# Final combine and store of the second expert pass: separate landing buffers for the last two batches, and half-batch adds and stores

A Trainium2 kernel in raw Bass, reviewed for correctness before it was run.

## The reference

~~~python
import numpy as np
import jax
import jax.numpy as jnp
def _softmax(x, axis=-1):
    return jax.nn.softmax(x, axis=axis)
def _gelu(x):
    return jax.nn.gelu(x, approximate=True)
def _silu(x):
    return jax.nn.silu(x)
def _sigmoid(x):
    return jax.nn.sigmoid(x)
def _layernorm(x, axis=-1, eps=1e-05):
    m = jnp.mean(x, axis=axis, keepdims=True)
    v = jnp.var(x, axis=axis, keepdims=True)
    return (x - m) / jnp.sqrt(v + eps)
def _scatter_add(tgt, idx, src, axis=0):
    return tgt.at[idx].add(src)
def _segment_sum(src, seg, n):
    return jax.ops.segment_sum(src, seg, n)
kernel_name = 'mk_macaron_d1_jaxref_r8_598669'
def setup_inputs(seed: int=0):
    np.random.seed(seed)
    _w = jnp.asarray
    def _L0_attn_setup():
        import jax, jax.numpy as jnp
        import numpy as np
        B_SZ, L, H, P = (4, 512, 128, 128)
        R_MIN, R_MAX, MAX_PHASE = (0.0, 1.0, 6.28)
        key = jax.random.key(seed)
        ks = jax.random.split(key, 8)
        inputs = jax.random.normal(ks[0], (B_SZ, L, H), dtype=jnp.float32)
        u1 = jax.random.uniform(ks[1], (P,))
        nu = -0.5 * jnp.log(u1 * (R_MAX ** 2 - R_MIN ** 2) + R_MIN ** 2)
        nu_log = jnp.log(nu)
        u2 = jax.random.uniform(ks[2], (P,))
        theta_log = jnp.log(MAX_PHASE * u2)
        B_re = jax.random.normal(ks[3], (P, H)) * jnp.sqrt(0.5 / P)
        B_im = jax.random.normal(ks[4], (P, H)) * jnp.sqrt(0.5 / P)
        C_re = jax.random.normal(ks[5], (H, P)) * jnp.sqrt(1.0 / H)
        C_im = jax.random.normal(ks[6], (H, P)) * jnp.sqrt(1.0 / H)
        D = jax.random.normal(ks[7], (H,))
        diag_lambda = jnp.exp(-jnp.exp(nu_log) + 1j * jnp.exp(theta_log))
        gamma_log = jnp.log(jnp.sqrt(1.0 - jnp.abs(diag_lambda) ** 2))
        return {'inputs': inputs, 'nu_log': nu_log.astype(jnp.float32), 'theta_log': theta_log.astype(jnp.float32), 'B_re': B_re.astype(jnp.float32), 'B_im': B_im.astype(jnp.float32), 'C_re': C_re.astype(jnp.float32), 'C_im': C_im.astype(jnp.float32), 'D': D.astype(jnp.float32), 'gamma_log': gamma_log.astype(jnp.float32)}
    _L0_attn_in = _L0_attn_setup()
    def _L0_ffn_setup():
        import jax, jax.numpy as jnp
        import numpy as np
        DIM = 128
        HIDDEN = 512
        N_EXPERTS = 8
        K = 2
        TEMP = 1.0
        def _expert_ffn(xf, wa, ba, wb, bb):
            h = xf @ wa.T + ba
            h1, h2 = jnp.split(h, 2, axis=-1)
            h = jax.nn.silu(h1) * h2
            return h @ wb.T + bb
        key = jax.random.key(seed)
        ks = jax.random.split(key, 7)
        s = 0.02
        x = jax.random.normal(ks[0], (4, 256, DIM), dtype=jnp.float32)
        router_w = jax.random.normal(ks[1], (N_EXPERTS, DIM), dtype=jnp.float32) * s
        router_b = jnp.zeros((N_EXPERTS,), dtype=jnp.float32)
        w1 = jax.random.normal(ks[2], (N_EXPERTS, 2 * HIDDEN, DIM), dtype=jnp.float32) * s
        b1 = jnp.zeros((N_EXPERTS, 2 * HIDDEN), dtype=jnp.float32)
        w2 = jax.random.normal(ks[3], (N_EXPERTS, DIM, HIDDEN), dtype=jnp.float32) * s
        b2 = jnp.zeros((N_EXPERTS, DIM), dtype=jnp.float32)
        return {'x': x, 'router_w': router_w, 'router_b': router_b, 'w1': w1, 'b1': b1, 'w2': w2, 'b2': b2}
    _L0_ffn_in = _L0_ffn_setup()
    _d = {'L0_attn_inputs': _L0_attn_in['inputs'], 'L0_attn_nu_log': _L0_attn_in['nu_log'], 'L0_attn_theta_log': _L0_attn_in['theta_log'], 'L0_attn_B_re': _L0_attn_in['B_re'], 'L0_attn_B_im': _L0_attn_in['B_im'], 'L0_attn_C_re': _L0_attn_in['C_re'], 'L0_attn_C_im': _L0_attn_in['C_im'], 'L0_attn_D': _L0_attn_in['D'], 'L0_attn_gamma_log': _L0_attn_in['gamma_log'], 'L0_ffn_router_w': _L0_ffn_in['router_w'], 'L0_ffn_router_b': _L0_ffn_in['router_b'], 'L0_ffn_w1': _L0_ffn_in['w1'], 'L0_ffn_b1': _L0_ffn_in['b1'], 'L0_ffn_w2': _L0_ffn_in['w2'], 'L0_ffn_b2': _L0_ffn_in['b2']}
    _x0 = _d['L0_attn_inputs']
    _d['L0_attn_inputs'] = jax.random.normal(jax.random.fold_in(jax.random.key(seed), 1), (4, 1024, 128), dtype=_x0.dtype)
    del _x0
    return _d
def reference(L0_attn_inputs, L0_attn_nu_log, L0_attn_theta_log, L0_attn_B_re, L0_attn_B_im, L0_attn_C_re, L0_attn_C_im, L0_attn_D, L0_attn_gamma_log, L0_ffn_router_w, L0_ffn_router_b, L0_ffn_w1, L0_ffn_b1, L0_ffn_w2, L0_ffn_b2):
    def _L0_attn_ref(inputs, nu_log, theta_log, B_re, B_im, C_re, C_im, D, gamma_log):
        import jax, jax.numpy as jnp
        import numpy as np
        B_SZ, L, H, P = (4, 512, 128, 128)
        R_MIN, R_MAX, MAX_PHASE = (0.0, 1.0, 6.28)
        batch_size, input_length, _ = inputs.shape
        Lambda = jnp.exp(-jnp.exp(nu_log) + 1j * jnp.exp(theta_log))
        Bmat = B_re + 1j * B_im
        Cmat = C_re + 1j * C_im
        gamma = jnp.exp(gamma_log)
        B_norm = Bmat * gamma[:, None]
        def apply_step(elem_i, elem_j):
            a_i, bu_i = elem_i
            a_j, bu_j = elem_j
            return (a_j * a_i, a_j * bu_i + bu_j)
        Ls = jnp.broadcast_to(Lambda, (batch_size, input_length, Lambda.shape[0]))
        Bu = jnp.einsum('ph,blh->blp', B_norm, inputs.astype(B_norm.dtype))
        _, xs = jax.lax.associative_scan(apply_step, (Ls, Bu), axis=1)
        Cx = jnp.einsum('hp,blp->blh', Cmat, xs).real
        Du = D * inputs
        return Cx + Du
    def _L0_ffn_ref(x, router_w, router_b, w1, b1, w2, b2):
        import jax, jax.numpy as jnp
        import numpy as np
        DIM = 128
        HIDDEN = 512
        N_EXPERTS = 8
        K = 2
        TEMP = 1.0
        def _expert_ffn(xf, wa, ba, wb, bb):
            h = xf @ wa.T + ba
            h1, h2 = jnp.split(h, 2, axis=-1)
            h = jax.nn.silu(h1) * h2
            return h @ wb.T + bb
        b, t, d = x.shape
        logits = (x @ router_w.T + router_b) / TEMP
        topk_val, topk_idx = jax.lax.top_k(logits, K)
        weights = jax.nn.softmax(topk_val, axis=-1)
        xf = x.reshape(-1, d)
        outs = jax.vmap(_expert_ffn, in_axes=(None, 0, 0, 0, 0))(xf, w1, b1, w2, b2)
        outs = jnp.transpose(outs, (1, 0, 2))
        idx = topk_idx.reshape(-1, K)
        gathered = jnp.take_along_axis(outs, idx[:, :, None], axis=1)
        combined = (gathered * weights.reshape(-1, K, 1)).sum(axis=1)
        return combined.reshape(b, t, d)
    x = L0_attn_inputs
    x = x + 0.5 * _L0_ffn_ref(_layernorm(x, axis=-1), L0_ffn_router_w, L0_ffn_router_b, L0_ffn_w1, L0_ffn_b1, L0_ffn_w2, L0_ffn_b2)
    x = x + _L0_attn_ref(_layernorm(x, axis=-1), L0_attn_nu_log, L0_attn_theta_log, L0_attn_B_re, L0_attn_B_im, L0_attn_C_re, L0_attn_C_im, L0_attn_D, L0_attn_gamma_log)
    x = x + 0.5 * _L0_ffn_ref(_layernorm(x, axis=-1), L0_ffn_router_w, L0_ffn_router_b, L0_ffn_w1, L0_ffn_b1, L0_ffn_w2, L0_ffn_b2)
    return x
_drawn_inputs = setup_inputs
def setup_inputs(seed=0):
    import zlib
    import numpy as np
    out = dict(_drawn_inputs(seed))
    spreads = {'L0_ffn_router_b': (0.0, 0.355), 'L0_ffn_b1': (0.0, 0.8), 'L0_ffn_b2': (0.0, 0.1)}
    factors = {'L0_ffn_w1': 8.0, 'L0_ffn_w2': 8.0}
    for name, (base, spread) in spreads.items():
        noise = np.random.default_rng([zlib.crc32(name.encode()), seed]).standard_normal(out[name].shape)
        drawn = base * np.exp(spread * noise) if base else spread * noise
        out[name] = jnp.asarray(drawn.astype(out[name].dtype))
    for name, factor in factors.items():
        out[name] = (out[name] * factor).astype(out[name].dtype)
    return out
~~~

## The kernel before

This version passed the check below.

Parts that the change does not touch are left out, as marked.

~~~python
from contextlib import ExitStack
import concourse.bass as bass
from concourse import mybir
FP32 = mybir.dt.float32
FP16 = mybir.dt.float16
I32 = mybir.dt.int32
ACT = mybir.ActivationFunctionType
ALU = mybir.AluOpType
AX = mybir.AxisListType.X
P = 128
BATCH, SEQ = 4, 1024
TOK = BATCH * SEQ
GT = SEQ // P
NE, HID, TOPK = 8, 512, 2
HB = HID // P
SLOT = 256
NTILE = TOPK * TOK // SLOT + NE - 1
REG = TOK + SLOT
ROWW = P + 2
WS = 16.0
OUTSIDE = 1 << 20
BIG = 3.0e38
TWO_PI = 6.283185307179586
PI = 3.14159274
LOG2_E, LN2_HIGH, LN2_LOW = 1.4426950408889634, 0.693359375, -2.12194440e-4
TWO_PI_PARTS = (6.28125, 0.0019350051879882812, 3.0199159819e-7)
EPS = 1e-5
BUFS = 2
STEP = 4
PEEL = 6
H0, H1 = 1, 1 + (NTILE - PEEL) // STEP
REST = PEEL + (H1 - H0) * STEP
HALF = SEQ // 2
CHUNK = 4
NC = SEQ // CHUNK
CQ = GT // CHUNK
TURNS = SEQ.bit_length() - 1
def macaron_block(nc, x, nu_log, theta_log, b_re, b_im, c_re_t, c_im_t, d_vec, gamma_log,
                  router_t, router_b, w1_t, b1_t, w2_t, b2, out):
    ctx = ExitStack()
    with ctx:
        def sb(name, shape, dt=FP32):
            return ctx.enter_context(nc.sbuf_tensor(name, shape, dt))
        def sem(name):
            return ctx.enter_context(nc.semaphore(name))
        rows_dram = [nc.dram_tensor(f"rows{f}", [NE * REG + SLOT, ROWW], FP32, kind="Internal").ap() for f in range(2)]
        y_dram = [nc.dram_tensor(f"y{f}", [TOPK * TOK, P], FP32, kind="Internal").ap() for f in range(2)]
        xres = sb("xres", [P, BATCH, GT, P])
        yin = sb("yin", [P, 2, TOPK, GT, P])
        xn = sb("xn", [P, 2, GT, P])
        xnt = sb("xnt", [P, 3, SEQ])
        rows = sb("rows", [P, TOPK, BATCH, GT, ROWW])
        bn = sb("bn", [P, GT, 6])
        mv = sb("mv", [P, 2, GT, 2])
# ... lines 55 to 73 left out
        rev_f = sb("rev_f", [P, 2 * NE + NTILE])
        dest_i = sb("dest_i", [P, TOPK, BATCH, GT], I32)
        lg = sb("lg", [P, GT, NE])
        m1 = sb("m1", [P, GT])
# ... lines 78 to 87 left out
        den = sb("den", [P, GT])
        wk = sb("wk", [P, TOPK, GT])
        slotf = sb("slotf", [P, GT, NE])
        slot1 = sb("slot1", [P, GT])
        slot_i = sb("slot_i", [P, TOPK, 2, BATCH, GT], I32)
        cnt = sb("cnt", [P, NE])
        cnt_i = sb("cnt_i", [P, NE], I32)
        ntile = sb("ntile", [P, NE])
        upto = sb("upto", [P, NE])
        ones8 = sb("ones8", [P, NE])
        unused = sb("unused", [P, 4])
        base8 = sb("base8", [P, NE])
        toff = sb("toff", [P, NTILE])
        tex = sb("tex", [P, NTILE])
        toff_i = sb("toff_i", [P, 2, NTILE], I32)
        tex_i = sb("tex_i", [P, 2, NTILE], I32)
        pad_i = sb("pad_i", [P, 2, NE], I32)
        padrow = sb("padrow", [P, 2, ROWW])
        xt = sb("xt", [P, STEP, 2, ROWW])
        dest = sb("dest", [P, STEP, 2], I32)
        weight = sb("weight", [P, STEP, 2])
        xt_t = sb("xt_t", [P, BUFS, 2, SLOT], FP16)
        gate = sb("gate", [P, HB, SLOT])
        act = sb("act", [P, HB, SLOT])
        yout = sb("yout", [P, STEP, 2, P])
        b_pow = sb("b_pow", [P, 2, CHUNK, P])
        bt_pow = sb("bt_pow", [P, 2, CHUNK, P])
        c_pow = sb("c_pow", [P, 2, CHUNK + 1, P])
        k_lag = sb("k_lag", [P, CHUNK, P])
        diag_d = sb("diag_d", [P, P])
        vec = sb("vec", [P, 4])
        lam = sb("lam", [P, 4])
        double = sb("double", [P, TURNS])
        trig = sb("trig", [P, 8, TURNS])
        turns_i = sb("turns_i", [P, TURNS], I32)
        ex = sb("ex", [P, 3, 4])
        ex_i = sb("ex_i", [P, 2, 4], I32)
        radius = sb("radius", [P, 3])
        power = sb("power", [P, 4, CHUNK])
        ctab = sb("ctab", [P, NC])
        stab = sb("stab", [P, NC])
        states = sb("states", [P, 2, 2, NC + 1])
        b2b = yin[0:2, 0, :, :, :].rearrange("p k t d -> p k (t d)")
        b2h = yin[0:2, 1, :, :, :].rearrange("p k t d -> p k (t d)").bitcast(FP16)
        ge_hi, ge_lo = [b[:, :, :].rearrange("p j s -> p (j s)")[:, 0:NTILE * NE].rearrange("p (t e) -> p t e", e=NE)
                        for b in (gate, act)]
        gate_flat, act_flat = [b[:, :, :].rearrange("p j s -> p (j s)") for b in (gate, act)]
        rot = [gate_flat[:, i * NC:(i + 1) * NC] for i in range(4)]
        yre, yim = [act_flat[:, i * NC:(i + 1) * NC] for i in range(2)]
        scaled = [b[:, i * P:(i + 1) * P] for b in (gate_flat, act_flat) for i in range(2 * HID // P)]
        acth = sb("acth", [P, BUFS, HB, SLOT], FP16)
        actl = sb("actl", [P, BUFS, HB, SLOT], FP16)
        bank = [ctx.enter_context(nc.psum_tensor(f"bank{i}", [P, 512], FP32)) for i in range(8)]
        up_ps, y_ps, t_ps = bank[0:4], bank[4:6], bank[6:8]
        rows16 = rows[:, :, :, :, 0:P].bitcast(FP16)
        xt16 = xt[:, :, :, 0:P].bitcast(FP16)
        logit_ps, rank_ps = bank[2], bank[3]
        t16 = [t[:, :].bitcast(FP16) for t in t_ps]
        s_xin = [sem(f"s_xin{g}") for g in range(BATCH)]
        s_small = sem("s_small")
        s_w = [sem(f"s_w{i}") for i in range(2)]
        s_pool = sem("s_pool")
        s_b2 = sem("s_b2")
        s_const = sem("s_const")
        s_ones = sem("s_ones")
        s_wh = sem("s_wh")
        s_wl = sem("s_wl")
        s_b1u = sem("s_b1u")
        s_rstd = sem("s_rstd")
        s_xn = sem("s_xn")
        s_tr = sem("s_tr")
        s_xnt = sem("s_xnt")
        s_hi = sem("s_hi")
        s_low = sem("s_low")
        s_logit = sem("s_logit")
        s_lg = sem("s_lg")
        s_dif = sem("s_dif")
        s_edif = sem("s_edif")
        s_oh = sem("s_oh")
        s_rank = sem("s_rank")
        s_slot = sem("s_slot")
        s_sent = sem("s_sent")
        s_cnt = sem("s_cnt")
        s_tab = sem("s_tab")
        s_pad = sem("s_pad")
        s_chain = sem("s_chain")
        s_xt = [sem(f"s_xt{i}") for i in range(STEP)]
        s_t = sem("s_t")
        s_xtt = sem("s_xtt")
        s_dest = sem("s_dest")
        s_bias = [sem(f"s_bias{i}") for i in range(STEP)]
        s_up = [sem(f"s_up{j}") for j in range(HB)]
        s_gate = [sem(f"s_gate{j}") for j in range(HB)]
        s_act = [sem(f"s_act{j}") for j in range(HB)]
        s_acth = [sem(f"s_acth{i}") for i in range(2)]
        s_actl = [sem(f"s_actl{i}") for i in range(2)]
        s_down = sem("s_down")
        s_yout = sem("s_yout")
        s_ygo = sem("s_ygo")
        s_xgo = sem("s_xgo")
        s_ysent = [sem(f"s_ysent{i}") for i in range(STEP)]
        s_yin = [[sem(f"s_yin{i}_{k}") for k in range(TOPK)] for i in range(2)]
        s_x1 = sem("s_x1")
        s_row = sem("s_row")
        s_bpow = sem("s_bpow")
        s_btr = sem("s_btr")
        s_bt = sem("s_bt")
        s_bu = sem("s_bu")
        s_bud = sem("s_bud")
        s_prod = sem("s_prod")
        s_cx = sem("s_cx")
        s_x2 = sem("s_x2")
        s_x3 = sem("s_x3")
        s_out = sem("s_out")
        order = [("ffn", 0, g) for g in range(BATCH)]
        order += [("lru", 0, 0), ("lru", 0, 1)]
        for g in range(BATCH):
            order += [("ffn", 1, g)] + ([("lru", 0, g + 2)] if g + 2 < BATCH else [])
        number = {inst: n for n, inst in enumerate(order)}
        def xnt_of(n):
            kind, f, g = order[n]
            return g % 2 if kind == "lru" else 2
        def sent_before(f, tile):
            count = lambda n: (n - tile % STEP + STEP - 1) // STEP
            return f * count(NTILE) + count(tile)
        def added(n):
            return s_x1, n + 1
        def wait(eng, semaphore, value):
            if not (isinstance(value, int) and value <= 0):
                eng.wait_ge(semaphore, value)
        def expert_tiles(eng, f, tile):
            def peeled(t):
                tile(t, t, lambda u: f * NTILE + t + u, lambda u, each: each * sent_before(f, t + u))
            for t in range(PEEL):
                peeled(t)
            with eng.Fori(H0, H1) as h:
                made = {}
                def value(step, const):
                    if (step, const) not in made:
                        made[step, const] = eng.snap(h * step + const)
                    return made[step, const]
                for t in range(PEEL, PEEL + STEP):
                    tile(t, value(STEP, t - STEP), lambda u: value(STEP, f * NTILE + t + u - STEP),
                         lambda u, each: value(each, each * (sent_before(f, t + u) - 1)))
            for t in range(REST, NTILE):
                peeled(t)
        block = ctx.enter_context(nc.Block())
        @block.sync
        def _(sp):
            small = [(rwt[:, :], router_t), (rbb[:, :], router_b.partition_broadcast(P)),
                     (b1g[:, :, :], b1_t), (b2b[:, 0, :], b2.partition_broadcast(2)),
                     (b_pow[:, 0, 0, :], b_re), (b_pow[:, 1, 0, :], b_im), (c_pow[:, 0, 0, :], c_re_t), (c_pow[:, 1, 0, :], c_im_t),
                     (vec[:, 0:1], nu_log), (vec[:, 1:2], theta_log), (vec[:, 3:4], d_vec), (vec[:, 2:3], gamma_log)]
            for g in range(BATCH):
                for c in range(2):
                    ts = slice(c * GT // 2, (c + 1) * GT // 2)
                    sp.dma_start(xres[:, g, ts, :], x[g].rearrange("(p t) d -> p t d", p=P)[:, ts, :])\
                        .then_inc(s_xin[g], 16)
                if g == 0:
                    for dst, src in small:
                        sp.dma_start(dst, src).then_inc(s_small, 16)
            for e in range(NE):
                if e >= 2:
                    sp.wait_ge(s_wl, 2 * (e - 1))
                sp.dma_start(wst[:, e % 2, 0:2 * HID], w1_t[:, e, :]).then_inc(s_w[e % 2], 16)
                sp.dma_start(wst[:, e % 2, 2 * HID:], w2_t[:, e, :]).then_inc(s_w[e % 2], 16)
            for f in range(2):
                sp.wait_ge(s_tab, f + 1)
                for e in range(NE):
                    row0 = sp.value_load(pad_i[0:1, f, e:e + 1], min_val=0, max_val=NE * REG - SLOT)
                    sp.dma_start(rows_dram[f][bass.ds(row0, SLOT), :].rearrange("(p r) w -> p r w", r=2),
                                 padrow[:, :, :]).then_inc(s_pad, 16)
                sp.dma_start(rows_dram[f][NE * REG:NE * REG + SLOT, :].rearrange("(p r) w -> p r w", r=2),
                             padrow[:, :, :]).then_inc(s_pad, 16)
                def load(t, s, n, dma):
                    row0 = sp.value_load(toff_i[0:1, f, bass.ds(s, 1)], min_val=0, max_val=NE * REG)
                    if t == 0:
                        sp.wait_ge(s_pad, 16 * (NE + 1) * (f + 1))
                        sp.wait_ge(s_sent, 16 * TOPK * BATCH * GT * (f + 1))
                    wait(sp, s_t, n(1 - STEP))
                    wait(sp, s_dest, n(1 - STEP))
                    sp.dma_start(xt[:, t % STEP, :, :],
                                 rows_dram[f][bass.ds(row0, SLOT), :].rearrange("(p r) w -> p r w", r=2))\
                        .then_inc(s_xt[t % STEP], 16)
                    expert = sp.value_load(tex_i[0:1, f, bass.ds(s, 1)], min_val=0, max_val=NE - 1)
                    wait(sp, s_act[HB - 1], n(1 - STEP))
                    sp.dma_start(bias[:, t % STEP, :].unsqueeze(1), b1g[:, bass.ds(expert, 1), :])\
                        .then_inc(s_bias[t % STEP], 16)
                sp.wait_ge(s_b1u, 1)
                expert_tiles(sp, f, load)
                for t in range(NTILE - STEP, NTILE):
                    sp.wait_ge(s_ysent[t % STEP], 32 * (sent_before(f, t) + 1))
                for g in range(BATCH):
                    n = f * BATCH + g
                    if n >= 2:
                        sp.wait_ge(*added(n - 2))
                    for k in range(TOPK):
                        sp.dma_start(yin[:, n % 2, k, :, :],
                                     y_dram[f].rearrange("(k b p t) d -> k b p t d", k=TOPK, b=BATCH, p=P)[k, g])\
                            .then_inc(s_yin[n % 2][k], 16)
            for g in range(BATCH):
                sp.wait_ge(*added(BATCH + g))
                sp.dma_start(out[g].rearrange("(p t) d -> p t d", p=P), xres[:, g, :, :]).then_inc(s_out, 16)
            sp.wait_ge(s_out, 16 * BATCH)
        @block.gpsimd
        def _(pool):
            pool.memset(ident[:, :], 0.0).then_inc(s_pool, 1)
            pool.memset(before[:, :], 1.0).then_inc(s_pool, 1)
            pool.iota(rev_i[:, 0:NE], pattern=[[-1, NE]], base=NE, channel_multiplier=0).then_inc(s_pool, 1)
            pool.iota(rev_i[:, NE:2 * NE], pattern=[[REG, NE]], base=0, channel_multiplier=0).then_inc(s_pool, 1)
            pool.iota(rev_i[:, 2 * NE:], pattern=[[1, NTILE]], base=0, channel_multiplier=0).then_inc(s_pool, 1)
            pool.iota(dest_i[:, :, :, :], pattern=[[TOK, TOPK], [SEQ, BATCH], [1, GT]], base=0,
                      channel_multiplier=GT).then_inc(s_pool, 1)
            pool.wait_ge(s_pool, 2)
            pool.affine_select(out=ident[:, :], in_=ident[:, :], compare_op=ALU.not_equal, fill=1.0, base=0,
                               pattern=[[-1, P]], channel_multiplier=1).then_inc(s_pool, 1)
            pool.affine_select(out=before[:, :], in_=before[:, :], compare_op=ALU.is_gt, fill=0.0, base=0,
                               pattern=[[1, P]], channel_multiplier=-1).then_inc(s_pool, 1)
            pool.memset(ones16[:, :], 1.0).then_inc(s_pool, 1)
            for m in range(TURNS):
                ins = pool.memset(double[:, m:m + 1], float(1 << m))
            ins.then_inc(s_pool, 1)
            def send_rows(f, g):
                pool.wait_ge(s_slot, f * BATCH + g + 1)
                for k in range(TOPK):
                    if k > 0:
                        pool.wait_ge(s_row, f * BATCH + g + 1)
                    for t in range(GT):
                        pool.indirect_dma_start(
                            out=rows_dram[f], out_offset=bass.IndirectOffsetOnAxis(ap=slot_i[:, k, f, g, t:t + 1], axis=0),
                            in_=rows[:, k, g, t, :], in_offset=None).then_inc(s_sent, 16)
            last_row = pool.to_reg(TOPK * TOK - 1)
            def take_meta(t, n, dma):
                pool.wait_ge(s_xt[t % STEP], dma(STEP, 16))
                wait(pool, s_ysent[t % STEP], dma(0, 32))
                pool.sem_inc(s_xgo, 1)
                pool.tensor_copy(dest[:, t % STEP, :], xt[:, t % STEP, :, P])
                pool.tensor_copy(weight[:, t % STEP, :], xt[:, t % STEP, :, P + 1]).then_inc(s_dest, 1)
            def send_y(f, t, n):
                pool.wait_ge(s_yout, n(1))
                pool.sem_inc(s_ygo, 1)
                for r in range(2):
# ... lines 330 to 344 left out
        def _(act_e):
            def normalise(n):
# ... lines 347 to 353 left out
                for t in range(GT):
                    ins = nc.scalar.activation(xn[:, n % 2, t, :], xres[:, g, t, :], ACT.Identity,
                                               scale=rstd[:, n % 2, t:t + 1], bias=shift[:, n % 2, t:t + 1])
                    if t % 4 == 3:
# ... lines 358 to 367 left out
            def high_part(f, g):
                n = number["ffn", f, g]
                act_e.wait_ge(s_xn, 2 * n + 2)
                if f > 0:
                    act_e.wait_ge(s_sent, 16 * TOPK * BATCH * GT)
                nc.scalar.copy(rows16[:, 0, g, :, 0:P], xn[:, n % 2, :, :]).then_inc(s_hi, 1)
            def rows_of(f, g):
# ... lines 375 to 457 left out
        def _(dve):
            count = [0]
            def link(ins):
                count[0] += 1
                ins.then_inc(s_chain, 1)
                dve.wait_ge(s_chain, count[0])
            V = nc.vector
            def over_e(a):
                return a.unsqueeze(2).to_broadcast([P, GT, NE])
            def over_t(a):
                return a.unsqueeze(1).to_broadcast([P, GT, NE])
            V.memset(ones8[:, :], 1.0).then_inc(s_ones, 1)
            V.memset(seen[:, :, 0, :], 0.0)
            link(V.memset(padrow[:, :, :], 0.0))
            link(V.memset(b2p[:, :], 0.0))
            link(V.memset(padrow[:, :, P:P + 1], float(OUTSIDE)))
            dve.wait_ge(s_pool, 9)
            V.tensor_copy(ident16[:, :], ident[:, :]).then_inc(s_const, 1)
            link(V.tensor_copy(rev_f[:, :], rev_i[:, :]))
            for k in range(TOPK):
                for g in range(BATCH):
                    ins = V.tensor_copy(rows[:, k, g, :, P:P + 1],
                                        dest_i[:, k, g, :].unsqueeze(2))
            link(ins)
            def measure(n):
                kind, f, g = order[n]
                for t in range(GT):
                    ins = V.bn_stats(bn[:, t, :], xres[:, g, t, :])
                link(ins)
                for t in range(GT):
                    ins = V.bn_aggr(mv[:, n % 2, t, :], bn[:, t, :])
                link(ins)
            def scales(n, count):
                if n + count > 2:
                    dve.wait_ge(s_xn, 2 * (n + count - 2))
                of = slice(n % 2, n % 2 + count)
                r, r_i, half_i = rstd[:, of, :], rstd[:, of, :].bitcast(I32), guess_i[:, of, :]
                v, square, minus_half_v = [newton[:, i, of, :] for i in range(3)]
# ... lines 496 to 508 left out
            def row_parts(f, g):
                n = number["ffn", f, g]
                dve.wait_ge(s_hi, f * BATCH + g + 1)
                V.tensor_tensor(rows16[:, 0, g, :, P:2 * P], xn[:, n % 2, :, :], rows16[:, 0, g, :, 0:P],
                                ALU.subtract).then_inc(s_low, 1)
# ... lines 514 to 519 left out
            def choose(f, g):
                q = f * BATCH + g
                dve.wait_ge(s_logit, q + 1)
                link(V.tensor_tensor(lg[:, :, :], logit_ps[:, 0:GT * NE].rearrange("p (t e) -> p t e", e=NE),
                                     over_t(rbb[:, :]), ALU.add))
# ... lines 525 to 530 left out
                V.tensor_tensor(oh[:, q % 2, :, :], oh1[:, :, :], oh2[:, :, :], ALU.add).then_inc(s_oh, 1)
                dve.wait_ge(s_oh, q + 1)
                link(V.tensor_reduce(seen1[:, :], oh[:, q % 2, :, :].rearrange("p t e -> p e t"), AX, ALU.add))
                V.tensor_tensor(seen[:, f, g + 1, :], seen[:, f, g, :], seen1[:, :], ALU.add).then_inc(s_lg, 1)
            def weights_and_slots(f, g):
                q = f * BATCH + g
                dve.wait_ge(s_edif, q + 1)
                link(V.tensor_scalar(den[:, :], edif[:, q % 2, :], 1.0, 2.0 * WS * WS, ALU.add, ALU.mult))
                link(V.reciprocal(wk[:, 0, :], den[:, :]))
                link(V.tensor_tensor(wk[:, 1, :], wk[:, 0, :], edif[:, q % 2, :], ALU.mult))
                for k in range(TOPK):
                    link(V.tensor_copy(rows[:, k, g, :, P + 1:P + 2], wk[:, k, :].unsqueeze(2)))
                dve.wait_ge(s_rank, q + 1)
                link(V.tensor_tensor(slotf[:, :, :], rank_ps[:, 0:GT * NE].rearrange("p (t e) -> p t e", e=NE),
                                     over_t(rev_f[:, NE:2 * NE]), ALU.add))
# ... lines 546 to 552 left out
            def tile_table(f):
                dve.wait_ge(s_cnt, f + 1)
                link(V.tensor_copy(cnt[:, :], rank_ps[:, 128:128 + NE]))
                link(V.tensor_scalar(cnt_i[:, :], cnt[:, :], float(SLOT - 1), None, ALU.add))
# ... lines 557 to 561 left out
                def grid(a):
                    return a.unsqueeze(1).to_broadcast([P, NTILE, NE])
                link(V.tensor_tensor(ge_hi[:, :, :], tiles.unsqueeze(2).to_broadcast([P, NTILE, NE]),
                                     grid(upto[:, :]), ALU.is_ge))
# ... lines 566 to 579 left out
                link(V.tensor_tensor(toff_i[:, f, :], toff[:, :], ge_lo[:, :, 0], ALU.add))
                V.tensor_scalar(tex_i[:, f, :], tex[:, :], float(NE - 1), None, ALU.min).then_inc(s_tab, 1)
                dve.wait_ge(s_tab, f + 1)
            def weight_low(e):
                for i, (hi, lo, a, b) in enumerate(((w1h, w1l, 0, 2 * HID), (w2h, w2l, 2 * HID, 2 * HID + HB * P))):
                    w = b - a
                    dve.wait_ge(s_wh, 2 * e + i + 1)
                    V.scalar_tensor_tensor(lo[:, e * w:(e + 1) * w], wst[:, e % 2, a:b], WS, hi[:, e * w:(e + 1) * w],
                                           ALU.mult, ALU.subtract).then_inc(s_wl, 1)
# ... lines 589 to 593 left out
            def exponential(dst, src, w):
                t, k, acc = [ex[:, i, 0:w] for i in range(3)]
                k_i, two_k = [ex_i[:, i, 0:w] for i in range(2)]
                link(V.tensor_scalar(t, src, -87.0, 88.0, ALU.max, ALU.min))
                link(V.tensor_scalar(k_i, t, LOG2_E, None, ALU.mult))
                link(V.tensor_copy(k, k_i))
# ... lines 600 to 620 left out
            def turns_of_angle():
                dve.wait_ge(s_pool, 10)
                link(V.tensor_scalar(angle, double[:, :], lam[:, 1:2], None, ALU.mult))
                link(V.tensor_scalar(turns_i[:, :], angle, 1.0 / TWO_PI, None, ALU.mult))
# ... lines 625 to 630 left out
                for i in range(2, 18):
                    factorial *= i
                    by_power[(i + 1) % 2].insert(0, (-1.0 if (i // 2) % 2 else 1.0) / factorial)
                of_sine, of_cosine = by_power
                pair = ((sine, of_sine), (cosine, of_cosine))
# ... lines 636 to 678 left out
            def turn_tables():
                V.memset(ctab[:, 0:1], 1.0)
                link(V.memset(stab[:, 0:1], 0.0))
                for m in range(NC.bit_length() - 1):
# ... lines 683 to 688 left out
                    link(V.scalar_tensor_tensor(stab[:, n:2 * n], stab[:, 0:n], c_n, rot[1][:, 0:n],
                                                ALU.mult, ALU.add))
            def add_outputs(f, g):
                n = f * BATCH + g
                for k in range(TOPK):
                    dve.wait_ge(s_yin[n % 2][k], 16 * (n // 2 + 1))
                    ins = V.tensor_tensor(xres[:, g, :, :], xres[:, g, :, :], yin[:, n % 2, k, :, :], ALU.add)
                    if k < TOPK - 1:
                        link(ins)
                ins.then_inc(s_x1, 1)
                if f == 0:
                    dve.wait_ge(s_x1, n + 1)
            def recurrence(g):
                dve.wait_ge(s_bu, g + 1)
                w_re, w_im = [ps[:, 0:NC].rearrange("n (q p) -> n p q", q=CQ) for ps in up_ps[0:2]]
                by_chunk = lambda a: a.rearrange("n (p q) -> n p q", q=CQ)
# ... lines 705 to 707 left out
                V.tensor_tensor(by_chunk(rot[3]), by_chunk(stab[:, :]), w_re, ALU.mult).then_inc(s_bud, 1)
                dve.wait_ge(s_bud, g + 1)
                V.tensor_tensor(rot[0], rot[0], rot[1], ALU.add)
                link(V.tensor_tensor(rot[2], rot[2], rot[3], ALU.subtract))
# ... lines 712 to 717 left out
                if g >= 2:
                    dve.wait_ge(s_cx, 2 * (g - 1))
                V.tensor_tensor(states[:, g % 2, 0, 1:], rot[0], rot[1], ALU.subtract)
                V.tensor_tensor(states[:, g % 2, 1, 1:], rot[2], rot[3], ALU.add).then_inc(s_prod, 1)
                dve.wait_ge(s_prod, g + 1)
            def add_recurrence(g):
                for c in range(2):
                    dve.wait_ge(s_cx, 2 * g + c + 1)
                    sl = xres[:, g, 4 * c:4 * c + 4, :].rearrange("p t d -> p (t d)")
                    ins = V.tensor_tensor(sl, sl, y_ps[c][:, :], ALU.add)
                ins.then_inc(s_x2, 1)
                dve.wait_ge(s_x2, g + 1)
            def first_statistics(g):
                dve.wait_ge(s_xin[g], 32)
                statistics(g)
            first_statistics(0)
            dve.wait_ge(s_small, 16 * 12)
            V.tensor_scalar(b1g[:, :, HB:2 * HB], b1g[:, :, HB:2 * HB], WS, None, ALU.mult).then_inc(s_b1u, 1)
            for g in range(BATCH):
# ... lines 737 to 746 left out
            for e in (NE - 2, NE - 1):
                weight_low(e)
            dve.wait_ge(s_b2, 3)
            link(V.tensor_tensor(b2b[:, 0, :], b2b[:, 1, :], b2h[:, 0, 0:NE * P], ALU.subtract))
            V.scalar_tensor_tensor(b2p[0:2, :], b2b[:, 0, :], ident[0:2, 1:2], b2h[:, 1, 0:NE * P],
# ... lines 752 to 754 left out
            def take_tile(t, n):
                dve.wait_ge(s_t, n(1))
                V.tensor_copy(xt_t[:, t % BUFS, :, :].rearrange("p a s -> p (a s)"),
                              t16[t % BUFS][:, 0:2 * SLOT]).then_inc(s_xtt, 1)
            def activate(t, j, n):
                wait(dve, s_actl[j // 2], n(0))
                dve.wait_ge(s_gate[j], n(1))
                V.scalar_tensor_tensor(act[:, j, :], up_ps[j][:, SLOT:], bias[:, t % STEP, HB + j:HB + j + 1],
                                       gate[:, j, :], ALU.add, ALU.mult).then_inc(s_act[j], 1)
            def act_low(t, half, n):
                dve.wait_ge(s_acth[half], n(1))
                h2 = slice(2 * half, 2 * half + 2)
                V.tensor_tensor(actl[:, t % BUFS, h2, :], act[:, h2, :], acth[:, t % BUFS, h2, :],
                                ALU.subtract).then_inc(s_actl[half], 1)
            def tile(t, s, n, dma):
                if 0 < t < NTILE - 1:
                    take_tile(t + 1, lambda u: n(u + 1))
                for j in range(3):
                    activate(t, j, n)
                act_low(t, 0, n)
                activate(t, 3, n)
                if t == 0:
                    take_tile(t + 1, lambda u: n(u + 1))
                act_low(t, 1, n)
            for f in range(2):
                if f > 0:
                    power_matrices()
                    turn_tables()
                    for g in range(2):
                        add_outputs(0, g)
                        statistics(number["lru", 0, g])
                    add_outputs(0, 2)
                    measure(number["lru", 0, 2])
                    recurrence(0)
                    for g in range(BATCH):
                        ffn = number["ffn", 1, g]
                        add_recurrence(g)
                        measure(ffn)
                        scales(ffn, 2 if g + 2 < BATCH else 1)
                        if 0 < g < BATCH - 1:
                            weights_and_slots(1, g - 1)
                        if g + 1 < BATCH:
                            recurrence(g + 1)
                        if g == 0:
                            add_outputs(0, 3)
                            measure(number["lru", 0, 3])
                        row_parts(1, g)
                        choose(1, g)
                        if g >= BATCH - 2:
                            weights_and_slots(1, g)
                    tile_table(1)
                take_tile(0, lambda u: f * NTILE + u)
                expert_tiles(dve, f, tile)
            for g in range(BATCH):
                add_outputs(1, g)
        @block.tensor
        def _(pe):
            T = nc.tensor
            def transpose_rows(n):
                for c in range(2):
                    pe.wait_ge(s_xn, 2 * n + c + 1)
                    if n >= 1:
                        pe.wait_ge(s_xnt, 2 * (n - 1) + c + 1)
                    for j in range(4):
                        ins = T.transpose(t_ps[c][:, j * P:(j + 1) * P], xn[:, n % 2, 4 * c + j, :], ident[:, :])
                    ins.then_inc(s_tr, 1)
            def logits(f, g):
                n, q = number["ffn", f, g], f * BATCH + g
                pe.wait_ge(s_xnt, 2 * n + 2)
                if q >= 1:
                    pe.wait_ge(s_oh, q)
                for t in range(GT):
                    ins = T.matmul(logit_ps[:, t * NE:(t + 1) * NE], xnt[:, 2, t * P:(t + 1) * P], rwt[:, :],
                                   start=True, stop=True)
                ins.then_inc(s_logit, 1)
            def rank(f, g):
                q = f * BATCH + g
                pe.wait_ge(s_oh, q + 1)
                if q >= 1:
                    pe.wait_ge(s_slot, q)
                ranks = rank_ps[:, 0:GT * NE].rearrange("p (t e) -> p t e", e=NE)
                T.matmul(ranks, before[:, :], oh[:, q % 2, :, :], start=True, stop=False)
                for t in range(GT - 1):
                    m = GT - 1 - t
                    T.matmul(ranks[:, t + 1:, :], ones16[:, :],
                             oh[:, q % 2, t, :].unsqueeze(1).to_broadcast([P, m, NE]), start=False, stop=False)
                T.matmul(ranks, ones16[:, :], seen[:, f, g, :].unsqueeze(1).to_broadcast([P, GT, NE]),
                         start=False, stop=True).then_inc(s_rank, 1)
                if g == BATCH - 1:
                    pe.wait_ge(s_lg, q + 1)
                    pe.wait_ge(s_slot, q + 1)
                    T.matmul(rank_ps[:, 128:128 + NE], ones16[:, :], seen[:, f, BATCH, :],
                             start=True, stop=True).then_inc(s_cnt, 1)
# ... lines 848 to 880 left out
            def cx(g, from_tokens):
# ... lines 882 to 885 left out
                for q in range(CQ):
                    for j in range(CHUNK):
                        o = y_ps[q][:, j * P:(j + 1) * P]
                        if from_tokens:
                            for i in range(j + 1):
                                t = q * CHUNK + i
                                T.matmul(o, xnt[:, g % 2, t * P:(t + 1) * P], k_lag[:, j - i, :],
                                         start=(j == 0 and i == 0), stop=False)
                        else:
                            for i in range(2):
                                ins = T.matmul(o, states[:, g % 2, i, q:q + CQ * (P - 1) + 1:CQ],
                                               c_pow[:, i, j + 1, :], start=False,
                                               stop=(j == CHUNK - 1 and i == 1))
                    if not from_tokens:
                        ins.then_inc(s_cx, 1)
            def transpose_tile(t, n, landed):
                pe.wait_ge(s_xt[t % STEP], landed)
                for a in range(2):
                    for r in range(2):
# ... lines 905 to 907 left out
            def expert_of(f, s):
                return nc.values_load(tex_i[0:1, f, bass.ds(s, 1)], engines=[mybir.EngineType.PE], min_val=0,
                                      max_val=NE - 1,
                                      skip_runtime_bounds_check_because="VectorE made the table's experts: "
# ... lines 912 to 925 left out
            def down(e_reg, t, n):
# ... lines 927 to 929 left out
                for r in range(2):
                    o = y_ps[t % BUFS][:, r * P:(r + 1) * P]
                    rs = slice(r * P, (r + 1) * P)
                    T.matmul(o, ones16[:, :], b2p[:, bass.ds(bias_at, P)], start=True, stop=False)
                    for c in range(HB):
# ... lines 935 to 939 left out
            def tile(f, t, s, n, dma, kept):
# ... lines 941 to 946 left out
                if t >= 1:
                    last = kept["expert"] if t - 1 in kept else expert_of(f, s - 1)
                    down(last, t - 1, lambda u: n(u - 1))
                kept.clear()
                kept[t] = True
                kept["expert"] = e_reg
            for f in range(2):
                b = f * NTILE
                if f > 0:
# ... lines 956 to 963 left out
                    for g in range(BATCH):
# ... lines 965 to 973 left out
                        rank(1, g)
                else:
                    pe.wait_ge(s_wl, 2 * NE)
                    pe.wait_ge(s_b2, 4)
# ... lines 978 to 986 left out
def _laid_out(inputs):
# ... lines 988 to 990 left out
    row = lambda v: v.reshape(-1)
    return [
        ("x", a["attn_inputs"]), ("nu_log", col(a["attn_nu_log"])), ("theta_log", col(a["attn_theta_log"])),
        ("b_re", a["attn_B_re"]), ("b_im", a["attn_B_im"]),
# ... lines 995 to 1002 left out
def kernel(**inputs):
# ... lines 1004 to 1009 left out
    for name, a in _laid_out(inputs):
        a = np.ascontiguousarray(a)
        arrays[f"in_{name}"] = a
        args.append(nc.dram_tensor(f"in_{name}", a.shape, mb.dt.from_np(a.dtype), kind="ExternalInput").ap())
    args.append(nc.dram_tensor("out_0", (BATCH, SEQ, P), mb.dt.float32, kind="ExternalOutput").ap())
    macaron_block(nc, *args)
    result = run_bass_kernel_spmd(nc, [arrays], core_ids=[0])
    return result.results[0]["out_0"]
~~~

## The change

The end of the kernel reads the experts' outputs back from DRAM, adds them to the residual and stores the result. The change removes the wait for a free `yin` slot: batches 2 and 3 of the second pass land in `late`, a view of `rows`, which has no further use once its rows have been sent. All four loads can then be issued at once. The add and the store of each batch are split into two halves, so that the first half is stored while the second is added.

~~~diff
--- before.py
+++ after.py
@@ -126,8 +126,10 @@
         power = sb("power", [P, 4, CHUNK])
         ctab = sb("ctab", [P, NC])
         stab = sb("stab", [P, NC])
         states = sb("states", [P, 2, 2, NC + 1])
+        late = rows[:, :, :, :, :].rearrange("p k b t w -> p (k b t w)")[:, 0:2 * TOPK * SEQ]\
+            .rearrange("p (i k t d) -> p i k t d", i=2, k=TOPK, t=GT)
         b2b = yin[0:2, 0, :, :, :].rearrange("p k t d -> p k (t d)")
         b2h = yin[0:2, 1, :, :, :].rearrange("p k t d -> p k (t d)").bitcast(FP16)
         ge_hi, ge_lo = [b[:, :, :].rearrange("p j s -> p (j s)")[:, 0:NTILE * NE].rearrange("p (t e) -> p t e", e=NE)
                         for b in (gate, act)]
@@ -197,8 +199,10 @@
         s_prod = sem("s_prod")
         s_cx = sem("s_cx")
         s_x2 = sem("s_x2")
         s_x3 = sem("s_x3")
+        s_x4 = sem("s_x4")
+        s_late = [[sem(f"s_late{i}_{k}") for k in range(TOPK)] for i in range(2)]
         s_out = sem("s_out")
         order = [("ffn", 0, g) for g in range(BATCH)]
         order += [("lru", 0, 0), ("lru", 0, 1)]
         for g in range(BATCH):
@@ -230,8 +234,12 @@
                     tile(t, value(STEP, t - STEP), lambda u: value(STEP, f * NTILE + t + u - STEP),
                          lambda u, each: value(each, each * (sent_before(f, t + u) - 1)))
             for t in range(REST, NTILE):
                 peeled(t)
+        def outputs_of(n):
+            return late if n >= BATCH + 2 else yin
+        def landed(n, k):
+            return (s_late[n % 2][k], 1) if n >= BATCH + 2 else (s_yin[n % 2][k], n // 2 + 1)
         block = ctx.enter_context(nc.Block())
         @block.sync
         def _(sp):
             small = [(rwt[:, :], router_t), (rbb[:, :], router_b.partition_broadcast(P)),
@@ -279,17 +287,20 @@
                     sp.wait_ge(s_ysent[t % STEP], 32 * (sent_before(f, t) + 1))
                 for g in range(BATCH):
                     n = f * BATCH + g
                     if n >= 2:
-                        sp.wait_ge(*added(n - 2))
+                        sp.wait_ge(*added(min(n - 2, BATCH - 1)))
                     for k in range(TOPK):
-                        sp.dma_start(yin[:, n % 2, k, :, :],
+                        sp.dma_start(outputs_of(n)[:, n % 2, k, :, :],
                                      y_dram[f].rearrange("(k b p t) d -> k b p t d", k=TOPK, b=BATCH, p=P)[k, g])\
-                            .then_inc(s_yin[n % 2][k], 16)
+                            .then_inc(landed(n, k)[0], 16)
             for g in range(BATCH):
-                sp.wait_ge(*added(BATCH + g))
-                sp.dma_start(out[g].rearrange("(p t) d -> p t d", p=P), xres[:, g, :, :]).then_inc(s_out, 16)
-            sp.wait_ge(s_out, 16 * BATCH)
+                for c in range(2):
+                    ts = slice(c * GT // 2, (c + 1) * GT // 2)
+                    sp.wait_ge(s_x4, 2 * g + c + 1)
+                    sp.dma_start(out[g].rearrange("(p t) d -> p t d", p=P)[:, ts, :], xres[:, g, ts, :])\
+                        .then_inc(s_out, 16)
+            sp.wait_ge(s_out, 16 * 2 * BATCH)
         @block.gpsimd
         def _(pool):
             pool.memset(ident[:, :], 0.0).then_inc(s_pool, 1)
             pool.memset(before[:, :], 1.0).then_inc(s_pool, 1)
@@ -805,9 +816,20 @@
                     tile_table(1)
                 take_tile(0, lambda u: f * NTILE + u)
                 expert_tiles(dve, f, tile)
             for g in range(BATCH):
-                add_outputs(1, g)
+                n = BATCH + g
+                for k in range(TOPK):
+                    semaphore, times = landed(n, k)
+                    dve.wait_ge(semaphore, 16 * times)
+                for c in range(2):
+                    ts = slice(c * GT // 2, (c + 1) * GT // 2)
+                    for k in range(TOPK):
+                        ins = V.tensor_tensor(xres[:, g, ts, :], xres[:, g, ts, :], outputs_of(n)[:, n % 2, k, ts, :],
+                                              ALU.add)
+                        if k < TOPK - 1:
+                            link(ins)
+                    ins.then_inc(s_x4, 1)
         @block.tensor
         def _(pe):
             T = nc.tensor
             def transpose_rows(n):
~~~

## The check

The check is the build for the chip, then a run in the instruction-level simulator with its race detector on. The run must end, and the outputs must be finite and agree with the reference within bounds. The ways it can end:

A. it passes
B. a data race: two accesses to the same memory (SBUF, PSUM or DRAM) that nothing orders, a PSUM bank conflict among them
C. a semaphore race: a wait that different increments can meet, or an increment or clear that is not ordered with a wait and can change what the wait sees
D. deadlock or hang: instructions wait on each other for ever, whether the build finds the cycle, the simulator stops, or the run times out
E. NaN or inf turns up in an output or on the way
F. wrong values: finite, but they differ from the reference by more than the check allows
G. a read of memory that was never written or still holds another tile's data, or an access out of bounds
H. the build refuses the kernel: no space, an operand or instruction that the hardware rules do not allow, or a check of the builder such as low-precision accumulation
I. the chip stops the program with an error

## The review, before the run

**`late` over `rows` (least trusted).** `rows` holds 2·4·8·130 = 8320 fp32 per partition. `late` takes the first 2·TOPK·SEQ = 4096 and splits them as 2·2·8·128. That is in bounds, and it lies inside the k = 0 half (4160). Earlier accesses must be finished before SP writes there, among them:
- The indirect sends read `rows`. In pass 1, SP's `load` at t == 0 waits `s_sent` for 16·2·4·8·2 = 2048. Exactly 128 sends of 16 exist, so all have landed. This wait is in the peeled part and precedes the new loads in SP's program order.
- VectorE writes the weight column in `weights_and_slots`, before the slots. Pool waits `s_slot` before sending, and `s_sent` carries that on to SP.
- ScalarE's `high_part` writes the high halves and raises `s_hi`. `row_parts` waits for it, and the slots and sends come later.
- VectorE's `row_parts` writes the low halves and raises `s_low`. The body of `rows_of` is not shown, but `s_row` is what releases the k = 1 sends. Pool waits `s_row` for every batch before its k = 1 sends, so that work also precedes the full `s_sent`.
- The destination-column writes happen once, at the start.

No visible code touches `rows` after the sends of pass 1. Of the shown aliases, only `rows16` shares this buffer.

**`yin` reuse.** `s_x1` now gets only the four increments of pass 0. The new wait is `added(min(n - 2, BATCH - 1))`.
- n = 2, 3, 4, 5 wait for 1, 2, 3, 4. These are the adds that last read the same slot.
- n = 6 and 7 wait for 4, which has long been met. They go to `late` slots 0 and 1, each used once.
- No shown wait asks `s_x1` for more than 4. The old `added(BATCH + g)` in the store loop is gone.

**Landing semaphores.** `s_yin[n % 2][k]` gets n = 0, 2, 4 or 1, 3, 5. The waits are 16·(n // 2 + 1), so 48 for n = 4 and 5. Successive loads on one semaphore are separated by the earlier add, so two of them cannot fill one wait. Each `s_late` semaphore has one DMA and a wait of 16. For the loads of the second pass, SP and VectorE take the semaphore from the same `landed` and the buffer from the same `outputs_of`, so they agree.

**Final adds.** VectorE waits for both k before any half. Within a half, `link(ins)` puts a semaphore wait between the k = 0 add and the k = 1 add that reads its result. The halves cover disjoint `ts`, so nothing is needed between them. The sum keeps its order: residual, k = 0, k = 1. Output and first input are exactly the same bytes, as before.

**Stores.** `s_x4` rises once per half, in order, only from VectorE. SP waits `2 * g + c + 1` and stores that half, and nothing writes it afterwards. `s_out` gets 8·16 = 128 and the last wait is `16 * 2 * BATCH` = 128. The DRAM slice has the same form as the input load.

**Deadlock.** SP issues all four loads without needing any final add, then waits on `s_x4`. VectorE needs only those loads. There is no cycle.

**Reads of y.** The waits on `s_ysent` for the last four tiles stand unchanged before all the loads.

**Build.** There is no new SBUF tensor. Five semaphores bring the count to about 88, against the 256 on the core that the Trainium skill's overview gives, of which some are reserved. `transpose_tile` has a parameter called `landed`, which only shadows the helper locally. The new local `n` in VectorE's block shadows nothing visible, since the helpers take their own.

**Uninitialised reads and numerics.** Each `late` slot is fully written for each k (8·128 per partition) before it is read. The bytes held fp16 pairs before, but they are replaced by whole fp32 rows.

What remains is code not shown that might touch `rows` or wait on `s_x1` above 4. The visible structure gives no reason for either.

Chances: A 90%, B 4%, C 1%, D 2%, E 0.5%, F 1%, G 0.5%, H 1%, I 0%.

Forecast: A

## The result

The version passed the check. It also gave the right result on a Trainium2 chip.

## An earlier try

An earlier version of this change failed with a semaphore race:

~~~text
SemaphoreRace: DVE (I-4499) waits for semaphore $167 s_yin0_0 >= 48, which can be met by SP (I-1153) (incremented it to 48) and also by SP (I-1159) (incremented it to 64): on hardware the wait may pass after either.
~~~

From that version to this one:

~~~diff
--- before.py
+++ after.py
@@ -195,18 +195,19 @@
         s_btr = sem("s_btr")
         s_bt = sem("s_bt")
         s_bu = sem("s_bu")
         s_bud = sem("s_bud")
         s_prod = sem("s_prod")
         s_cx = sem("s_cx")
         s_x2 = sem("s_x2")
         s_x3 = sem("s_x3")
         s_x4 = sem("s_x4")
+        s_late = [[sem(f"s_late{i}_{k}") for k in range(TOPK)] for i in range(2)]
         s_out = sem("s_out")
         order = [("ffn", 0, g) for g in range(BATCH)]
         order += [("lru", 0, 0), ("lru", 0, 1)]
         for g in range(BATCH):
             order += [("ffn", 1, g)] + ([("lru", 0, g + 2)] if g + 2 < BATCH else [])
         number = {inst: n for n, inst in enumerate(order)}
         def xnt_of(n):
             kind, f, g = order[n]
             return g % 2 if kind == "lru" else 2
@@ -230,18 +231,20 @@
                         made[step, const] = eng.snap(h * step + const)
                     return made[step, const]
                 for t in range(PEEL, PEEL + STEP):
                     tile(t, value(STEP, t - STEP), lambda u: value(STEP, f * NTILE + t + u - STEP),
                          lambda u, each: value(each, each * (sent_before(f, t + u) - 1)))
             for t in range(REST, NTILE):
                 peeled(t)
         def outputs_of(n):
             return late if n >= BATCH + 2 else yin
+        def landed(n, k):
+            return (s_late[n % 2][k], 1) if n >= BATCH + 2 else (s_yin[n % 2][k], n // 2 + 1)
         block = ctx.enter_context(nc.Block())
         @block.sync
         def _(sp):
             small = [(rwt[:, :], router_t), (rbb[:, :], router_b.partition_broadcast(P)),
                      (b1g[:, :, :], b1_t), (b2b[:, 0, :], b2.partition_broadcast(2)),
                      (b_pow[:, 0, 0, :], b_re), (b_pow[:, 1, 0, :], b_im), (c_pow[:, 0, 0, :], c_re_t), (c_pow[:, 1, 0, :], c_im_t),
                      (vec[:, 0:1], nu_log), (vec[:, 1:2], theta_log), (vec[:, 3:4], d_vec), (vec[:, 2:3], gamma_log)]
             for g in range(BATCH):
                 for c in range(2):
@@ -283,19 +286,19 @@
                 for t in range(NTILE - STEP, NTILE):
                     sp.wait_ge(s_ysent[t % STEP], 32 * (sent_before(f, t) + 1))
                 for g in range(BATCH):
                     n = f * BATCH + g
                     if n >= 2:
                         sp.wait_ge(*added(min(n - 2, BATCH - 1)))
                     for k in range(TOPK):
                         sp.dma_start(outputs_of(n)[:, n % 2, k, :, :],
                                      y_dram[f].rearrange("(k b p t) d -> k b p t d", k=TOPK, b=BATCH, p=P)[k, g])\
-                            .then_inc(s_yin[n % 2][k], 16)
+                            .then_inc(landed(n, k)[0], 16)
             for g in range(BATCH):
                 for c in range(2):
                     ts = slice(c * GT // 2, (c + 1) * GT // 2)
                     sp.wait_ge(s_x4, 2 * g + c + 1)
                     sp.dma_start(out[g].rearrange("(p t) d -> p t d", p=P)[:, ts, :], xres[:, g, ts, :])\
                         .then_inc(s_out, 16)
             sp.wait_ge(s_out, 16 * 2 * BATCH)
         @block.gpsimd
         def _(pool):
@@ -810,19 +813,20 @@
                         choose(1, g)
                         if g >= BATCH - 2:
                             weights_and_slots(1, g)
                     tile_table(1)
                 take_tile(0, lambda u: f * NTILE + u)
                 expert_tiles(dve, f, tile)
             for g in range(BATCH):
                 n = BATCH + g
                 for k in range(TOPK):
-                    dve.wait_ge(s_yin[n % 2][k], 16 * (n // 2 + 1))
+                    semaphore, times = landed(n, k)
+                    dve.wait_ge(semaphore, 16 * times)
                 for c in range(2):
                     ts = slice(c * GT // 2, (c + 1) * GT // 2)
                     for k in range(TOPK):
                         ins = V.tensor_tensor(xres[:, g, ts, :], xres[:, g, ts, :], outputs_of(n)[:, n % 2, k, ts, :],
                                               ALU.add)
                         if k < TOPK - 1:
                             link(ins)
                     ins.then_inc(s_x4, 1)
         @block.tensor
~~~

## Which parts matter

Each of these was run through the same check:

- the change without its part at lines 283 to 291 (from `sp.wait_ge(*added(n - 2))`) of the kernel before: deadlocked ("DeadlockException: Deadlock detected! / simulate(): machine quiescent with 5 timeline(s) still parked — deadlock: /   core 0 I-1159: parked on SemWait { wait: SyncWait { sync_type: semaphore, id: 171, ant_name: Some("s_x1"), wait_mode: sem_ge_imm, wait_value: Some(5), wait_reg: None }, receive_overhead_ns: 0 }")
- the change without its part at lines 809 to 809 (from `add_outputs(1, g)`) of the kernel before: deadlocked ("DeadlockException: Deadlock detected! / simulate(): machine quiescent with 6 timeline(s) still parked — deadlock: /   core 0 I-1165: parked on SemWait { wait: SyncWait { sync_type: semaphore, id: 182, ant_name: Some("s_x4"), wait_mode: sem_ge_imm, wait_value: Some(1), wait_reg: None }, receive_overhead_ns: 0 }")

## Why

**Landing semaphores decide this version.** The kernel before issued the load for n = 6 only after `sp.wait_ge(*added(n - 2))`, that is `s_x1` >= 5. That increment came from the add of n = 4, which had already passed its own wait of 48 on `s_yin[0][k]`. So the old slot wait also kept two loads from counting on one semaphore at once.

The change caps the wait at `added(min(n - 2, BATCH - 1))`, `s_x1` >= 4, which pass 0 has met long before. The earlier try did this with separate buffers but still incremented `s_yin[n % 2][k]`. Its counts on `s_yin0_0` were 16·(4 // 2 + 1) = 48 for n = 4 and 16·(6 // 2 + 1) = 64 for n = 6. The detector refused it: the wait "can be met by SP (I-1153) (incremented it to 48) and also by SP (I-1159) (incremented it to 64)".

The Trainium skill's page "DMA: Bandwidth & Descriptors" gives the harm. A DMA's 16 is the sum of completions on separate engines, so a later DMA's early completions can fill an earlier DMA's count. VectorE could then add bytes of `yin` slot 0 still left from n = 2, which are finite but wrong (not run).

Now `landed(n, k)` gives n = 6 and 7 the four `s_late` semaphores, each with one DMA and one wait of 16. On `s_yin`, n = 4 is issued after `s_x1` >= 3 and n = 5 after >= 4. Each comes after the add that consumed the previous load on its semaphore.

**`s_x1` and `s_x4` must change on both engines.**
- Without the part at 283 to 291, SP keeps the old waits. VectorE's final loop adds n = 4 and 5 but raises `s_x4` and not `s_x1`, so `s_x1` ends at 4. SP, before its load of n = 6, is parked on `s_x1` with `wait_value: Some(5)`. By the code, VectorE next waits on `s_late[0][0]`, which SP never raises.
- Without the part at 809, SP issues all four loads and then parks on `s_x4` with `wait_value: Some(1)`, which nothing raises. By the code, `add_outputs(1, 2)` also waits for 64 on `s_yin[0][0]`, which stops at 48. The printed part of that message shows only the wait on `s_x4`.

**`late` over `rows`.** `rows` has 2·4·8·130 = 8320 fp32 per partition, and `late` takes the first 4096. The last shown readers are Pool's indirect sends. SP waits `s_sent` for 16·64·2 = 2048 at t == 0 of pass 1, before the tile loads and so before the final loads in its own order.

The condition `n >= BATCH + 2` matters too. If `outputs_of` chose `late` in pass 0, it would overwrite part of the destination column of `rows`, which the shown code writes only once, at the start (not run).

**Halves.** `s_x4` rises once per half from VectorE alone, and SP waits `2 * g + c + 1` before storing that half. `link(ins)` orders the two adds inside a half. `s_out` receives 8·16 = 128, and the last wait is `16 * 2 * BATCH`.

**Not settled.** No run removes the `s_sent` wait or shifts `late`, so that ordering rests on the code and on the clean pass of the whole. Neither deadlock run tests the `s_late` split by itself; the earlier try does. Nothing shown measures what time the change saves.

## On a chip

The version gave the right result on a Trainium2 chip, but one right run does not exclude a rare timing fault. The behaviour of the chip that bears on this change is the piecewise completion of DMAs, since "DMA: Bandwidth & Descriptors" in the Trainium skill describes a semaphore rising in parts as each engine's data lands. With one DMA per `s_late` semaphore and consumed loads on `s_yin`, the code gives that behaviour no count of these loads to confuse.

## The review in hindsight

The forecast of A was right. The step that decided it is the paragraph on landing semaphores: "Successive loads on one semaphore are separated by the earlier add, so two of them cannot fill one wait. Each `s_late` semaphore has one DMA and a wait of 16." That is exactly the property the earlier try lacked, and it was closed with the listed waits of 1, 2, 3 and 4 for n = 2 to 5.

The deadlock paragraph also held. It put SP's four loads before its `s_x4` waits and saw that none of them needs a final add. The two runs with a part left out show what happens when the engines disagree on `s_x1` and `s_x4`.

The review named `late` over `rows` as the place of least trust. The evidence shown puts the sharper risk in the semaphores, because the earlier try failed there with the separate buffers already in place. The review did check that place, so this is a matter of ranking and no error. Its estimate of about 88 semaphores agrees with the declarations.

## What to carry to other kernels

When a change drops a wait that kept a buffer slot from being reused too early, check what else that wait ordered. Here it also kept two DMAs from counting on one semaphore. A load that may now be in flight beside an earlier one, and that is waited for separately from it, needs its own semaphore as well as its own buffer. When increments move to a new semaphore, list every wait on the old one and its final count: in the run without SP's part, a wait for 5 on a semaphore that ends at 4 stopped the machine.
